# A change to a kernel

A Trainium2 kernel in raw Bass. Each change is traced through the code before it is run; then its result is given, and at the end why.

## The inputs

From the reference program:

~~~python
kernel_name = 'mk_decoder_postln_d1_seqx_r8_bb5d4b'
~~~

The reference program's inputs, by name, type and shape:

~~~text
x: float32 [32, 64, 512]
ctx_4096: float32 [32, 64, 512]
L0_attn_Win: float32 [64, 512]
L0_attn_bin: float32 [64]
L0_attn_ln1_w: float32 [4, 64]
L0_attn_ln1_b: float32 [4, 64]
L0_attn_phz_re: float32 [4, 64]
L0_attn_phz_im: float32 [4, 64]
L0_attn_lc_re: float32 [4, 64]
L0_attn_lc_im: float32 [4, 64]
L0_attn_sc_lin: float32 [4, 64]
L0_attn_ln2_w: float32 [4, 64]
L0_attn_ln2_b: float32 [4, 64]
L0_attn_W1: float32 [4, 256, 64]
L0_attn_b1: float32 [4, 256]
L0_attn_W2: float32 [4, 64, 256]
L0_attn_b2: float32 [4, 64]
L0_attn_lnl_w: float32 [64]
L0_attn_lnl_b: float32 [64]
L0_attn_Wout: float32 [512, 64]
L0_attn_bout: float32 [512]
L0_ffn_weight: float32 [512, 512]
L0_ffn_bias: float32 [512]
~~~

## The kernel

This version passes the check below. Parts that the changes do not touch are left out, as marked.

~~~python
from contextlib import ExitStack
import concourse.bass as bass
import numpy as np
from concourse import mybir
ALU = mybir.AluOpType
ACT = mybir.ActivationFunctionType
AX_X = mybir.AxisListType.X
F32 = mybir.dt.float32
BF16 = mybir.dt.bfloat16
I32 = mybir.dt.int32
P = 128
NB = 32
L = 64
V = 512
D = 64
F = 256
DEPTH = 4
EPS = 1e-5
ROWS = NB * L
PAIRS = ROWS // P
LAST = PAIRS - 1
# ... lines 22 to 24 left out
N = 512
VC = V // P
BLK = 32
NBLK = V // BLK
TOP = 8
NG = VC * 2
SETS = 4
WROW = PAIRS - VC
MAGIC = 1.5 * 2.0 ** 22
# ... lines 34 to 38 left out
def correlation_matrices():
# ... lines 40 to 49 left out
    last = np.eye(L)[L - 1:]
    y, x, corr, back = forms(2 * np.pi * np.arange(1, 32) / L)
    cy = np.concatenate([y, one, alt, last])
    xq = np.concatenate([x, one, alt, zero])
# ... lines 54 to 59 left out
    on = nback / 2
    def both(c, of=(0, 1)):
        m = np.zeros((P, P))
        for s in of:
# ... lines 64 to 75 left out
    mats = [both(ctx, (0,)), both(ctx, (1,)), diagonal(ny[HEAD:]), both(xq),
# ... lines 77 to 88 left out
CTX_RING = 4
SLOTS = 2 * DEPTH
LANE_BANK = (6, 7, 5, 4)
def context_lanes():
    lanes, used = {}, [0] * len(LANE_BANK)
    for t in range(PAIRS):
# ... lines 95 to 99 left out
class Chain:
    def __init__(self, eng, sem):
        self.eng, self.sem, self.n = eng, sem, 0
    def __call__(self, ins):
        ins.then_inc(self.sem, 1)
        self.n += 1
        return self.n
    def wait(self, mark):
        self.eng.wait_ge(self.sem, mark)
    def then_wait(self, ins):
        self.wait(self(ins))
def build(nc, xT, x, ctx_in, consts_in, winT, w1T, w2T, woutT, cols, wq_in, rows, out):
    with ExitStack() as stack:
        def sb(name, shape, dt=F32):
            return stack.enter_context(nc.sbuf_tensor(name, shape, dt))
        def sem(name):
            return stack.enter_context(nc.semaphore(name))
        ps = stack.enter_context(nc.psum_tensor("ps", [P, 8 * N], F32))
        def bank(b):
            return ps[:, b * N:(b + 1) * N]
        ctxf = sb("ctxf", [P, PAIRS * 3 * N])
        X = sb("X", [P, PAIRS * N])
        big = sb("big", [P, 16 * N])
        H = sb("H", [P, HC])
        consts = sb("consts", [P, NMAT * P])
        ident_bf = sb("ident_bf", [P, P], BF16)
        ctx_ring = sb("ctx_ring", [P, CTX_RING * N])
        win_sb = sb("win_sb", [P, VC * D])
        w1d = sb("w1d", [P, DEPTH * F])
        w2_all = sb("w2_all", [P, DEPTH * 2 * D])
        woz = sb("woz", [P, 2 * V])
        ones = sb("ones", [SPLIT, P], BF16)
        wqT = sb("wqT", [P, VC * V], BF16)
        rows_sb = sb("rows_sb", [P, 2 * V])
        raw = sb("raw", [P, NCOLS])
        tab = sb("tab", [P, DEPTH * T_LEN])
        bc = sb("bc", [P, 1 + 8 + VC])
        base = sb("base", [P, DEPTH + 1])
        sm = sb("sm", [P, 24 * DEPTH])
        eps = sb("eps", [P, 1])
        lnv = sb("lnv", [P, 3 * SETS * 8])
        m8 = sb("m8", [P, 2 * NG * TOP])
        e8 = sb("e8", [P, NG * TOP])
        w8 = sb("w8", [P, NG * TOP])
        den = sb("den", [P, 3 * NG])
        qs = sb("qs", [P, 2 * 2 * NBLK])
# ... lines 146 to 152 stand in the diff
        hid = [piece(k) for k in (3, 11, 12, 13)]
        hid_last = [piece(4 + q) for q in range(4)]
        U1, U2 = piece(6), piece(7)
        SQ_LAST, RS_LAST = piece(13), piece(6)
        SQ, RS, XN = ([piece(k), piece(8 + k)] for k in range(3))
        VB, MB = piece(14), piece(15)
        HB = [bank(b) for b in (4, 2, 0, 5)]
        HB_LAST = [bank(b) for b in (2, 4, 7, 3)]
        XC = [bank(3), bank(1)]
        PQ = piece(0, 2)
        CR = [piece(2 + k) for k in range(2)]
        REST, G, PART, WN, WT = (piece(4 + k) for k in range(5))
        part = ctxf[0:SPLIT, (3 * PAIRS - 2) * N:(3 * PAIRS - 1) * N].bitcast(BF16)
        bias3 = win_sb[0:SPLIT, :].bitcast(BF16)
        PW = [piece(9 + k) for k in range(3)]
        JUNK = [piece(12), piece(13), PART]
        def mat(k):
            return consts[:, k * P:(k + 1) * P]
        s_cols, s_consts, s_mats, s_win_in, s_w2_in, s_wout_in, s_rows, s_x, s_xlate, s_wq_in = (
            sem(n) for n in ("s_cols", "s_consts", "s_mats", "s_win_in", "s_w2_in", "s_wout_in", "s_rows", "s_x",
                             "s_xlate", "s_wq_in"))
        s_w1 = [sem(f"s_w1_{k}") for k in range(DEPTH)]
        s_cform = [sem(f"s_cform{k}") for k in range(len(LANE_BANK))]
        s_fe = [sem(f"s_fe{k}") for k in range(len(LANE_BANK))]
        s_xt = [sem(f"s_xt{k}") for k in range(4)]
        s_ctx = [sem(f"s_ctx{k}") for k in range(CTX_RING)]
        s_dve, s_actc, s_pool = sem("s_dve"), sem("s_actc"), sem("s_pool")
        (s_zero, s_eps, s_mag, s_tanh, s_winc, s_bc, s_idb, s_winmm, s_b1, s_base, s_b1sum, s_w1s, s_sq1, s_var1, s_rs1, s_xn1, s_silu, s_scan,
         s_xc, s_sq2, s_var2, s_rs2, s_xn2, s_w2c, s_hidmm, s_act, s_mlp, s_hn) = (
            sem(n) for n in ("s_zero", "s_eps", "s_mag", "s_tanh", "s_winc", "s_bc", "s_idb", "s_winmm", "s_b1",
                             "s_base", "s_b1sum", "s_w1s", "s_sq1", "s_var1", "s_rs1", "s_xn1", "s_silu", "s_scan", "s_xc", "s_sq2", "s_var2",
                             "s_rs2", "s_xn2", "s_w2c", "s_hidmm", "s_act", "s_mlp", "s_hn"))
        s_amax, s_scaled, s_magic, s_qd, s_qt, s_qe = (
            [sem(f"{n}_{k}") for k in "wx"]
            for n in ("s_amax", "s_scaled", "s_magic", "s_qd", "s_qt", "s_qe"))
        (s_xb, s_xblate, s_y, s_q, s_pq, s_c, s_ce, s_m8, s_d8, s_e8, s_den, s_l8, s_gs, s_g, s_mr, s_wn, s_wt, s_wte,
         s_w, s_pw, s_o, s_bias, s_f, s_r2, s_out, s_store, s_brow) = (
# ... lines 190 to 195 stand in the diff
            return t[bass.ts(k + g * (PAIRS // 2), P), :]
        def row(n):
            return X[:, bass.ts(n, N)]
        def column(l, k):
            at = l * T_LEN + T_VEC + k
            return tab[:, at:at + 1]
        def context_copied(eng, copy, t, f):
            lane, before = LANES[t, f]
            eng.wait_ge(s_cform[lane], before + 1)
            copy(ctxf[:, (3 * t + f) * N:(3 * t + f + 1) * N], bank(LANE_BANK[lane])).then_inc(s_fe[lane], 1)
        def stats(k, n):
            return lnv[:, (SETS * k + n % SETS) * 8:(SETS * k + n % SETS + 1) * 8]
        def here(n):
            return 0 <= n < PAIRS
        block = stack.enter_context(nc.Block())
        @block.sync
        def _(sp):
            sp.dma_start(raw[:, :], cols).then_inc(s_cols, 16)
            sp.dma_start(win_sb[:, :].rearrange("p (c d) -> p c d", c=VC),
                         winT.rearrange("(c p) d -> p c d", p=P)).then_inc(s_win_in, 16)
            sp.dma_start(consts[:, IDENT * P:], consts_in[:, IDENT * P:]).then_inc(s_mats, 16)
            sp.dma_start(rows_sb[0:SPLIT, V:2 * V], rows[V:2 * V].partition_broadcast(SPLIT)).then_inc(s_brow, 16)
            for cc in range(2):
                for g in range(2):
                    k = 2 * cc + g
                    sp.dma_start(piece(4 * k, 4).rearrange("p (c r) -> p c r", c=VC),
                                 xT.rearrange("(c p) r -> p c r", p=P)[:, :, g * HC + cc * N:g * HC + (cc + 1) * N]
                                 ).then_inc(s_xt[k], 16)
            sp.dma_start(consts[:, 0:IDENT * P], consts_in[:, 0:IDENT * P]).then_inc(s_consts, 16)
            for r in range(2):
                sp.dma_start(ctx_ring[:, r * N:(r + 1) * N], pair_rows(ctx_in, r // 2, r % 2)).then_inc(s_ctx[r], 16)
            sp.dma_start(w2_all[:, :].rearrange("p (l d) -> p l d", d=D),
                         w2T.rearrange("(l p) d -> p l d", p=P)).then_inc(s_w2_in, 16)
            def layer_weights(l):
                for g in range(2):
                    sp.dma_start(w1d[g * D:(g + 1) * D, l * F:(l + 1) * F],
                                 w1T[bass.ts(l, D), :]).then_inc(s_w1[l], 16)
            for l in range(DEPTH):
                layer_weights(l)
            sp.dma_start(X[:, WROW * N:].rearrange("p (t k) -> p t k", t=VC),
                         wq_in.rearrange("(t p) k -> p t k", p=P)).then_inc(s_wq_in, 16)
            for r in range(2, 4):
                sp.dma_start(ctx_ring[:, r * N:(r + 1) * N], pair_rows(ctx_in, r // 2, r % 2)).then_inc(s_ctx[r], 16)
            sp.wait_ge(s_zero, 1)
            for g in range(2):
                sp.dma_start(woz[g * D:(g + 1) * D, g * V:(g + 1) * V], woutT).then_inc(s_wout_in, 16)
            sp.dma_start(rows_sb[:, 0:V], rows[0:V].partition_broadcast(P)).then_inc(s_rows, 16)
            def load_x(k0, k1, s):
                for g in range(2):
                    sp.dma_start(X[:, :].rearrange("p (k g c) -> p k g c", g=2, c=V)[:, k0:k1, g, :],
                                 x[g * HC + k0 * P:g * HC + k1 * P, :].rearrange("(k p) c -> p k c", p=P)
                                 ).then_inc(s, 16)
            load_x(0, WROW // 2, s_x)
            def context_rows(t):
                for f in range(3):
                    lane, before = LANES[t - CTX_RING, f]
                    sp.wait_ge(s_cform[lane], before + 1)
                r = t % CTX_RING
                sp.dma_start(ctx_ring[:, r * N:(r + 1) * N], pair_rows(ctx_in, t // 2, t % 2)).then_inc(s_ctx[r], 16)
            for t in range(CTX_RING, PAIRS):
# ... lines 256 to 264 stand in the diff
            mm = nc.tensor.matmul
            pe.wait_ge(s_mats, 16)
            pe.wait_ge(s_cols, 16)
            mm(bank(2)[:, 0:DEPTH], mat(CENTER), raw[:, B2 * DEPTH:(B2 + 1) * DEPTH], start=True, stop=True)
            mm(bank(2)[:, DEPTH:DEPTH + 1], mat(CENTER), raw[:, BIN:BIN + 1], start=True, stop=True,
               ).then_inc(s_bc, 1)
            pe.wait_ge(s_winc, 1)
            for cc in range(2):
                for g in range(2):
                    pe.wait_ge(s_xt[2 * cc + g], 16)
                for c in range(VC):
                    if cc == 1 and c == 2:
                        pe.wait_ge(s_sq1, 1)
                        mm(bank(0), mat(MEAN), SQ[0], start=True, stop=True).then_inc(s_var1, 1)
                    for g in range(2):
                        last = mm(XC[cc][g * D:(g + 1) * D, :], win_sb[:, c * D:(c + 1) * D],
                                  piece(4 * (2 * cc + g) + c), start=(c == 0), stop=(c == VC - 1),
                                  skip_group_check=True)
                last.then_inc(s_winmm, 1)
            def context_form(t, f):
# ... lines 285 to 289 left out
                mm(bank(LANE_BANK[lane]), mat((CY_0, CY_1, CY_C)[f])[half, :], ctx_ring[half, r * N:(r + 1) * N],
# ... lines 291 to 300 left out
            def projection(n):
                if here(n):
                    pe.wait_ge(s_hn, 1 if n < PAIRS // 2 else 2)
                    if n == 0:
                        pe.wait_ge(s_wout_in, 32)
                    if n >= 1:
                        pe.wait_ge(s_sum[0], n)
                    mm(bank(0), H[:, n // 2 * P:(n // 2 + 1) * P], woz[:, n % 2 * V:(n % 2 + 1) * V],
                       start=True, stop=True).then_inc(s_y, 1)
            def query_forms(n):
                if here(n):
                    pe.wait_ge(s_ln[0], n + 1)
                    for b in range(2):
                        if n >= 3:
                            pe.wait_ge(s_pw, 3 * n - 7 + b)
                        elif n >= 1:
                            pe.wait_ge(s_pq, 2 * n - 1 + b)
                        half = slice(b * L, (b + 1) * L)
                        mm(bank(5 + b)[0:EVEN, :], mat(XQ_A)[half, 0:EVEN], row(n)[half, :], start=True, stop=True
                           ).then_inc(s_q, 1)
            def correlation(n):
                if here(n):
                    pe.wait_ge(s_pq, 2 * n + 2)
                    if n == 0:
                        pe.wait_ge(s_act, 4 * SLOTS)
                    if n >= 1:
                        pe.wait_ge(s_ce, n)
                    for j in range(VC):
                        for b in range(2):
                            last = mm(ps[:, 2 * N + j * P + b * L:2 * N + j * P + (b + 1) * L],
                                      PQ[0:EVEN, b * N + j * P:b * N + (j + 1) * P], mat(IC_E)[0:EVEN, 0:L],
                                      start=True, stop=True)
                    last.then_inc(s_c, 1)
            def weights_to_time(n):
                if here(n):
# ... lines 336 to 344 stand in the diff
                                                   WN[:, j * P:(j + 1) * P], mat(IDENT))
                    last.then_inc(s_wt, 1)
            def weight_rest_forms(n):
                if here(n):
                    pe.wait_ge(s_wte, n + 1)
                    if n == 0:
                        pe.wait_ge(s_act, 4 * SLOTS)
                    if n >= 1:
                        pe.wait_ge(s_pw, 3 * n - 2)
                    mm(bank(7), mat(XW_C), WT, start=True, stop=True).then_inc(s_w, 1)
            def weight_forms(n):
                if here(n):
                    for b in range(2):
                        pe.wait_ge(s_pq, min(2 * n + 5 + b, 2 * PAIRS))
                        half = slice(b * L, (b + 1) * L)
                        mm(bank(5 + b), mat(XW_A)[half, :], WT[half, :], start=True, stop=True).then_inc(s_w, 1)
            def out_rest(n):
                if here(n):
                    pe.wait_ge(s_pw, 3 * n + 1)
                    if n == 0:
                        pe.wait_ge(s_rs1, SLOTS + 2)
                    if n >= 1:
                        pe.wait_ge(s_sum[1], n)
                        pe.wait_ge(s_amax[1], n)
                    mm(bank(4), mat(OI_C), PW[0], start=True, stop=False, skip_group_check=True)
            def out_even(n):
                if here(n):
                    for b in range(2):
                        pe.wait_ge(s_pw, 3 * n + 2 + b)
# ... lines 374 to 389 stand in the diff
                        pe.wait_ge(s_qe[0], VC)
# ... lines 391 to 400 stand in the diff
                for j in range(k):
                    mm(bank(0), ident_bf[:, :], wqT[:, j % VC * V:(j % VC + 1) * V], start=True, stop=True)
            def mixed(m):
                o, l = 1 - m % 2, (m - 1) // 2
                hs = hid_last if m == SLOTS else hid
                for j in range(2):
# ... lines 407 to 413 stand in the diff
                last.then_inc(s_mlp, 1)
            def slot(m):
                s, o, l = m % 2, 1 - m % 2, (m - 1) // 2
                first, second, early = m < SLOTS, m >= 1, m == SLOTS
                hb = HB_LAST if early else HB
                if second:
                    pe.wait_ge(s_sq1, m + 1)
                    mm(bank(0), mat(MEAN), SQ[s], start=True, stop=True).then_inc(s_var1, 1)
                    pe.wait_ge(s_scan, m)
                    mm(XC[o], mat(CENTER), U1, start=False, stop=False, skip_group_check=True).then_inc(s_xc, 1)
                    context_rest(2 * m - 1)
                    if m == 1:
                        pe.wait_ge(s_b1sum, 1)
                    pe.wait_ge(s_sq2, m)
                    mm(bank(2), mat(MEAN), SQ[o], start=True, stop=True).then_inc(s_var2, 1)
                if m == 0:
# ... lines 430 to 433 left out
                if m == 0:
                    pe.wait_ge(s_base, 1)
                    for k in range(DEPTH):
                        pe.wait_ge(s_w1[k], 32)
                        for j in range(2):
                            at = 8 + 2 * k + j
                            last = mm(bank(2)[:, at:at + 1], w1d[0:D, k * F + j * P:k * F + (j + 1) * P],
                                      raw[0:D, LN2_B * DEPTH + k:LN2_B * DEPTH + k + 1], start=True, stop=True)
                    last.then_inc(s_b1, 1)
# ... lines 443 to 446 left out
                if second:
                    pe.wait_ge(s_w1s, l + 1)
                    pe.wait_ge(s_xn2, m)
                    for j in range(2):
                        for g in range(2):
# ... lines 452 to 454 left out
                            mm(hb[2 * j + g], w1d[g * D:(g + 1) * D, l * F + j * P:l * F + (j + 1) * P],
# ... lines 456 to 459 left out
                    context_pair(2 * m + 1)
                if second and not early:
                    if m == 1:
                        pe.wait_ge(s_w2c, 1)
                    mixed(m)
            for m in range(SLOTS + 1):
                slot(m)
            for t in range(1, PAIRS + 11):
                weights_to_time(t - 7)
                out_even(t - 8)
                weight_rest_forms(t - 7)
                weight_forms(t - 7)
                feed_forward(t - 10)
                if t == LAST + 7:
                    pe.wait_ge(s_sum[0], PAIRS)
                if LAST + 7 <= t < LAST + 10:
# ... lines 476 to 482 stand in the diff
                    pe.wait_ge(s_sq1, SLOTS + 2)
                    mm(bank(4), mat(MEAN), SQ_LAST, start=True, stop=True).then_inc(s_var1, 1)
                quantized_to_channels(t - 9)
                if LAST + 7 <= t < LAST + 10:
                    kept_busy(DRAIN_BUSY[t - LAST - 7][1])
                out_rest(t - 7)
                projection(t)
                if t == 2:
                    mixed(SLOTS)
        @block.scalar
        def _(act):
            a = nc.scalar.activation
            nc.scalar.preload_act_table_set("silu_and_others")
            act.wait_ge(s_mag, 1)
            a(sm[:, 4 * DEPTH:5 * DEPTH], sm[:, 3 * DEPTH:4 * DEPTH], ACT.Sqrt).then_inc(s_tanh, 1)
            act.wait_ge(s_mag, 2)
# ... lines 499 to 502 left out
            def copy(to, of):
                return a(to, of, ACT.Copy)
            squared, scaled_by = {}, {}
            def squares(k, n):
                if here(n):
                    st = stats(k, n)
                    act.wait_ge(s_sum[k], n + 1)
                    if n:
                        chain.wait(squared[k, n - 1])
                    squared[k, n] = chain(a(JUNK[k], row(n), ACT.Square, bias=st[:, 0:1], scale=-float(V),
                                         accum_out=st[:, 2:3]))
                    chain(nc.scalar.mul(st[:, 1:2], st[:, 0:1], -1.0 / V))
            def inverse_root(k, n):
                st = stats(k, n)
                chain.wait(squared[k, n])
                chain.then_wait(a(st[:, 3:4], st[:, 2:3], ACT.Ln, bias=eps[:, :], scale=1.0 / V ** 3))
                return a(st[:, 4:5], st[:, 3:4], ACT.Exp, scale=-0.5)
            def factors(k, n):
                if here(n):
                    st = stats(k, n)
                    chain.then_wait(inverse_root(k, n))
                    scaled_by[k, n] = chain(a(st[:, 5:6], st[:, 1:2], ACT.Copy, scale=st[:, 4:5]))
            def last_factors(n):
                if here(n):
                    inverse_root(2, n).then_inc(s_r2, 1)
            def normalise(k, n):
                if here(n):
                    st = stats(k, n)
                    chain.wait(scaled_by[k, n])
                    a(row(n), row(n), ACT.Identity, bias=st[:, 5:6], scale=st[:, 4:5]).then_inc(s_ln[k], 1)
            def corr_out(n):
                if here(n):
# ... lines 535 to 538 left out
                    a(CR[n % 2], bank(2), ACT.Copy).then_inc(s_ce, 1)
            def top_exponentials(n):
                if here(n):
                    act.wait_ge(s_d8, n + 1)
                    a(e8[:, :], e8[:, :], ACT.Exp).then_inc(s_e8, 1)
            def log_sum(n):
                if here(n):
                    act.wait_ge(s_den, n + 1)
                    if n >= 1:
                        act.wait_ge(s_gs, n)
                    a(den[:, NG:2 * NG], den[:, 0:NG], ACT.Ln).then_inc(s_l8, 1)
            def probabilities(n):
                if here(n):
                    act.wait_ge(s_gs, n + 1)
                    a(w8[:, :], w8[:, :], ACT.Exp).then_inc(s_g, 1)
                    a(G, G, ACT.Exp).then_inc(s_g, 1)
            def weights_out(n):
                if here(n):
                    act.wait_ge(s_wt, n + 1)
                    if n >= 1:
# ... lines 559 to 569 stand in the diff
                hb, hs = (HB_LAST, hid_last) if early else (HB, hid)
                if m < 2:
                    act.wait_ge(s_base, 1)
                    act.wait_ge(s_winmm, m + 1)
                else:
                    act.wait_ge(s_base, 2)
                    act.wait_ge(s_mlp, m - 1)
                a(SQ[s], XC[s], ACT.Square, bias=base[:, m // 2:m // 2 + 1]).then_inc(s_sq1, 1)
                if second:
                    context_copied(act, copy, 2 * m - 1, 0)
                act.wait_ge(s_var1, m + 1)
                chain.then_wait(a(RS[s], bank(0), ACT.Ln, bias=eps[:, :]))
                a(RS[s], RS[s], ACT.Exp, scale=-0.5).then_inc(s_rs1, 1)
                if second:
                    act.wait_ge(s_xc, m)
                    a(SQ[o], XC[o], ACT.Square, bias=base[:, l:l + 1]).then_inc(s_sq2, 1)
                    context_copied(act, copy, 2 * m - 1, 2)
                    act.wait_ge(s_var2, m)
                    chain.then_wait(a(RS[o], bank(2), ACT.Ln, bias=eps[:, :]))
# ... lines 589 to 606 left out
            def weight_channels(l):
                act.wait_ge(s_qt[0], l + 1)
                a(wqT[:, :].rearrange("p (c n) -> p c n", c=VC)[:, :, bass.ts(l, P)],
                  bank(4 if l == VC - 1 else 2).bitcast(BF16)[:, 0:V].rearrange("p (c n) -> p c n", c=VC), ACT.Copy).then_inc(s_qe[0], 1)
            for m in range(SLOTS + 1):
                slot(m)
            for t in range(PAIRS + 10):
                squares(0, t)
                corr_out(t - 3)
                if t == 3:
                    weight_channels(VC - 1)
# ... lines 618 to 631 left out
                if t == 4:
                    act.wait_ge(s_var1, SLOTS + 2)
                    chain.then_wait(a(RS_LAST, bank(4), ACT.Ln, bias=eps[:, :]))
                    a(RS_LAST, RS_LAST, ACT.Exp, scale=-0.5).then_inc(s_rs1, 1)
                probabilities(t - 3)
        @block.gpsimd
        def _(pool):
            g_ = nc.gpsimd
            chain = Chain(pool, s_pool)
            g_.memset(woz[:, :], 0.0).then_inc(s_zero, 1)
            g_.memset(ones[:, :], 1.0)
            chain.then_wait(g_.memset(ends[:, :].bitcast(F32), 2.0 ** 127))
            def blocks(ap):
                return ap.rearrange("p (b k) -> p b k", k=BLK)
            def scaled(which, src, par, count):
                pool.wait_ge(s_amax[which], count)
                top = qs[:, 2 * par * NBLK:(2 * par + 1) * NBLK]
                inverse = qs[:, (2 * par + 1) * NBLK:(2 * par + 2) * NBLK]
# ... lines 650 to 657 stand in the diff
                             rows_sb[:, 0:V].unsqueeze(1).broadcast_to([P, n1 - n0, V]), accum_op=ALU.add
                             ).then_inc(s, 16)
            def weights_rounded(l):
                chain.wait(weight_sum[l])
# ... lines 662 to 668 stand in the diff
                pool.wait_ge(s_xn1, m + 1)
                if m % 2 == 0:
                    if l >= 1:
                        weights_rounded(l - 1)
                        pool.wait_ge(s_qd[0], l)
                    scaled(0, row(WROW + l), l % 2, l + 1)
                else:
                    pool.wait_ge(s_magic[0], l + 1)
                    chain.then_wait(g_.tensor_scalar(VB, VB, 1.5, -1.5, ALU.min, ALU.max))
                    weight_sum[l] = chain(g_.tensor_tensor(VB, VB, MB, ALU.add))
            pool.wait_ge(s_base, 1)
            for l in range(DEPTH):
                add = g_.tensor_tensor(base[:, l + 1:l + 2], base[:, l:l + 1], column(l, B2), ALU.add)
                if l < DEPTH - 1:
                    chain.then_wait(add)
                else:
# ... lines 685 to 687 left out
            for l in range(DEPTH):
                g_.tensor_scalar(w1d[:, l * F:(l + 1) * F], w1d[:, l * F:(l + 1) * F],
# ... lines 690 to 696 left out
            pool.wait_ge(s_hn, 1)
            weights_rounded(VC - 1)
            pool.wait_ge(s_xlate, 32)
            add_bout(WROW, PAIRS, s_xblate)
# ... lines 701 to 704 left out
            def top_differences(n):
                if here(n):
# ... lines 707 to 709 left out
                    top = tops(n)
                    g_.tensor_tensor(groups(e8[:, :], TOP), top, top[:, :, 0:1].broadcast_to([P, NG, TOP]),
                                     ALU.subtract).then_inc(s_d8, 1)
            def differences(n):
                if here(n):
# ... lines 715 to 719 left out
                    top, sh = tops(n), den[:, 2 * NG:3 * NG].unsqueeze(2)
                    chain.then_wait(g_.tensor_tensor(sh, top[:, :, 0:1], den[:, NG:2 * NG].unsqueeze(2), ALU.add))
                    chain(g_.tensor_tensor(groups(w8[:, :], TOP), top, sh.broadcast_to([P, NG, TOP]), ALU.subtract))
                    g_.tensor_tensor(groups(G, L), groups(CR[n % 2], L), sh.broadcast_to([P, NG, L]),
                                     ALU.subtract).then_inc(s_gs, 1)
            def chosen(n):
                if here(n) and n < LAST:
                    pool.wait_ge(s_mr, n + 1)
                    if n >= 1:
                        pool.wait_ge(s_wt, n)
                    g_.tensor_tensor(WN, G, REST, ALU.subtract).then_inc(s_wn, 1)
            def clamped(n):
                if here(n) and n < LAST:
                    pool.wait_ge(s_magic[1], n + 1)
                    chain.then_wait(g_.tensor_scalar(VB, VB, 1.5, -1.5, ALU.min, ALU.max))
                    return chain(g_.tensor_tensor(VB, VB, MB, ALU.add))
            def rounded_off(n, mark):
# ... lines 737 to 745 stand in the diff
                    pool.wait_ge(s_r2, n + 1)
                    g_.tensor_scalar(row(n), row(n), st[:, 1:2], st[:, 4:5], ALU.add, ALU.mult).then_inc(s_out, 1)
            def block_scaled(n):
                if here(n) and n < LAST:
                    if n == 0:
                        pool.wait_ge(s_qd[0], VC)
                    else:
                        pool.wait_ge(s_qd[1], n)
                    scaled(1, row(n), n % 2, n + 1)
            for t in range(PAIRS + 8):
                block_scaled(t - 3)
                chosen(t - 1)
                top_differences(t)
                finished(t - 7)
                mark = clamped(t - 3)
                differences(t)
                rounded_off(t - 3, mark)
        @block.vector
        def _(dve):
            v_ = nc.vector
            tt, ts, stt = v_.tensor_tensor, v_.tensor_scalar, v_.scalar_tensor_tensor
# ... lines 767 to 776 left out
            def col(ap):
                return ap.unsqueeze(2)
# ... lines 779 to 782 left out
            do(ts(s_(2), s_(0), 0.0, None, ALU.is_equal))
            tt(s_(3), s_(0), s_(2), ALU.add).then_inc(s_mag, 1)
            dve.wait_ge(s_win_in, 16)
            wv = win_sb[:, :].rearrange("p (c d) -> p c d", c=VC)
            do(v_.tensor_reduce(bc[:, 9:9 + VC], wv, AX_X, ALU.add))
            do(ts(bc[:, 9:9 + VC], bc[:, 9:9 + VC], 1.0 / D, None, ALU.mult))
            tt(wv, wv, bc[:, 9:9 + VC].unsqueeze(2).broadcast_to([P, VC, D]), ALU.subtract).then_inc(s_winc, 1)
# ... lines 790 to 793 left out
            do(ts(s_(6), s_(6), 0.5, None, ALU.mult))
            ch(v_.reciprocal(s_(7), s_(6)))
            ch(tt(s_(8), vec(PHZ_RE), s_(2), ALU.add))
            do(ts(s_(11), s_(2), -1.0, 1.0, ALU.mult, ALU.add))
# ... lines 798 to 805 left out
            while m < L:
# ... lines 807 to 811 left out
                cm, nm = (col(s_(k)).broadcast_to([P, DEPTH, m]) for k in (12, 13))
# ... lines 813 to 821 left out
            scl = col(vec(SCL)).broadcast_to([P, DEPTH, L])
# ... lines 823 to 829 left out
            do(v_.tensor_copy(tb(T_R, L), col(s_(16)).broadcast_to([P, DEPTH, L])))
# ... lines 831 to 837 left out
            ch(v_.tensor_copy(tb(T_VEC + B2), col(bank(2)[:, 0:DEPTH])))
            ch.wait(ch.n)
            v_.tensor_copy(base[:, 0:1], bank(2)[:, DEPTH:DEPTH + 1]).then_inc(s_base, 1)
# ... lines 841 to 844 left out
            bias, b0, b1 = rows_sb[0:SPLIT, V:2 * V], part[:, 0:V], part[:, V:2 * V]
# ... lines 846 to 849 left out
            ch(ts(b0, b0, one_of(0), None, ALU.mult))
            ch(ts(b1, b1, one_of(1), None, ALU.mult))
            do(ts(bias, bias, one_of(2), None, ALU.mult))
            do(tt(b0, b0, b1, ALU.add))
            def bias_rows():
                dve.wait_ge(s_winmm, 2)
                tt(bias3[:, :], b0, bias, ALU.add).then_inc(s_bias, 1)
                v_.tensor_copy(ident_bf[:, :], mat(IDENT)).then_inc(s_idb, 1)
            def centred_weights():
# ... lines 859 to 861 left out
                do(ts(bc[:, 1:9], bc[:, 1:9], 1.0 / D, None, ALU.mult))
                tt(w2v, w2v, bc[:, 1:9].unsqueeze(2).broadcast_to([P, 8, D]), ALU.subtract).then_inc(s_w2c, 1)
            def blocks(ap):
                return ap.rearrange("p (b k) -> p b k", k=BLK)
            def scales(which, src, par, most):
                do(v_.tensor_reduce(most, blocks(src), AX_X, ALU.max, apply_absolute_value=True))
                ts(qs[:, 2 * par * NBLK:(2 * par + 1) * NBLK].bitcast(I32), most.bitcast(I32), 0x7F800000, None,
                   ALU.bitwise_and).then_inc(s_amax[which], 1)
            def magic(which, count):
                dve.wait_ge(s_scaled[which], count)
                do(ts(MB.bitcast(I32).rearrange("p (b k) -> p k b", k=BLK), VB.bitcast(I32).rearrange("p (b k) -> p k b", k=BLK),
                      0x7F800000, None, ALU.bitwise_and))
                ts(MB, MB, 0.25, MAGIC, ALU.max, ALU.mult).then_inc(s_magic[which], 1)
            def seqs(ap):
                return ap.rearrange("p (s t) -> p s t", t=L)
            def table(l, at):
                at += l * T_LEN
                return tab[:, at:at + L].unsqueeze(1).broadcast_to([P, SEQ // 2, L])
            def tables(l, at, n):
                at += l * T_LEN
                return (tab[:, at:at + 2 * n].rearrange("p (v t) -> p v t", v=2).unsqueeze(2)
                        .broadcast_to([P, 2, SEQ // 2, n]))
            VS, US = (piece(k, 2).rearrange("p (v s t) -> p v s t", v=2, t=L) for k in (4, 6))
            def residual(k, m, b):
                st = stats(k, m)
                stt(row(m), bank(b), 0.0, row(m), ALU.add, ALU.add, accum_out=st[:, 0:1]).then_inc(s_sum[k], 1)
            def attended(n):
                if here(n):
# ... lines 890 to 894 left out
            def crossed(n):
                if here(n):
# ... lines 897 to 900 left out
            def fed(n):
                if here(n):
                    dve.wait_ge(s_f, n + 1)
                    if n >= SETS:
                        dve.wait_ge(s_out, n - SETS + 1)
                    residual(2, n, 1)
            def query_products(n):
                if here(n):
                    for b in range(2):
# ... lines 910 to 912 left out
                        at = (3 * n + b) * N
                        tt(PQ[0:EVEN, b * N:(b + 1) * N], bank(5 + b)[0:EVEN, :], ctxf[0:EVEN, at:at + N], ALU.mult
                           ).then_inc(s_pq, 1)
            def largest(n):
                if here(n):
# ... lines 918 to 920 left out
                    top = m8[:, n % 2 * NG * TOP:(n % 2 + 1) * NG * TOP]
                    for g in range(NG):
                        last = v_.max(top[:, g * TOP:(g + 1) * TOP], CR[n % 2][:, g * L:(g + 1) * L])
                    last.then_inc(s_m8, 1)
            def top_sum(n):
                if here(n):
# ... lines 927 to 931 left out
            def without_largest(n):
                if here(n):
# ... lines 934 to 936 left out
                    for g in range(NG):
                        last = v_.match_replace(REST[:, g * L:(g + 1) * L], w8[:, g * TOP:(g + 1) * TOP],
                                                G[:, g * L:(g + 1) * L], 0.0)
                    last.then_inc(s_mr, 1)
            def weight_products(n):
                if here(n):
                    for b, (to, chunk) in enumerate(((7, 2), (5, 0), (6, 1))):
                        dve.wait_ge(s_w, 3 * n + b + 1)
                        if n >= 1:
                            dve.wait_ge(s_o, n)
                        at = (3 * n + chunk) * N
                        tt(PW[b], bank(to), ctxf[:, at:at + N], ALU.mult).then_inc(s_pw, 1)
            def block_scales(n):
                if here(n):
                    dve.wait_ge(s_ln[1], n + 1)
                    if n >= 2:
                        dve.wait_ge(s_qd[1], n - 1)
                    dve.wait_ge(s_sum[1], n + 1)
# ... lines 955 to 961 stand in the diff
                    dve.wait_ge(s_wt, n)
                    tt(WN, G, REST, ALU.subtract).then_inc(s_wn, 1)
            def last_quantized(n):
                if n == LAST:
                    vb, mb = H[:, 0:N], H[:, N:2 * N]
                    top, inverse = (qs[:, (2 * (n % 2) + k) * NBLK:(2 * (n % 2) + k + 1) * NBLK] for k in range(2))
                    dve.wait_ge(s_amax[1], n + 1)
                    do(tt(inverse.bitcast(I32), ends[:, :], top.bitcast(I32), ALU.subtract))
                    do(tt(blocks(vb), blocks(row(n)), inverse.unsqueeze(2).broadcast_to([P, NBLK, BLK]), ALU.mult))
                    do(ts(mb.bitcast(I32), vb.bitcast(I32), 0x7F800000, None, ALU.bitwise_and))
                    ch(ts(mb, mb, 0.25, MAGIC, ALU.max, ALU.mult))
# ... lines 973 to 981 stand in the diff
                do(stt(h, XC[s], base[:, DEPTH:DEPTH + 1], rs, ALU.add, ALU.mult))
                ts(h, h, raw[:, LNL_W:LNL_W + 1], raw[:, LNL_B:LNL_B + 1], ALU.mult, ALU.add).then_inc(s_hn, 1)
            def slot(m):
                s, o, l, lo = m % 2, 1 - m % 2, m // 2, (m - 1) // 2
                first, second, early = m < SLOTS, m >= 1, m == SLOTS
                rf = RS[s]
                if second:
                    context_copied(dve, v_.tensor_copy, 2 * m - 2, 1)
                if m == 1:
                    dve.wait_ge(s_b1, 1)
                    tt(tb(T_VEC + B1_0, 2), tb(T_VEC + B1_0, 2), bank(2)[:, 8:8 + 2 * DEPTH]
                       .rearrange("p (l j) -> p l j", j=2), ALU.add).then_inc(s_b1sum, 1)
                if first:
                    dve.wait_ge(s_base, 1 if m < 2 else 2)
                    dve.wait_ge(s_rs1, m + 1)
                    stt(XN[s], XC[s], base[:, l:l + 1], RS[s], ALU.add, ALU.mult).then_inc(s_xn1, 1)
# ... lines 998 to 1003 left out
                elif first and s == 0:
                    scales(0, row(WROW + l), l % 2, qa[:, :])
                elif first:
                    magic(0, l + 1)
# ... lines 1008 to 1011 left out
                if first and second:
                    context_copied(dve, v_.tensor_copy, 2 * m, 2)
                    context_copied(dve, v_.tensor_copy, 2 * m, 0)
                if first:
                    dve.wait_ge(s_silu, m + 1)
                    do(tt(VS, seqs(SQ[s]).unsqueeze(1).broadcast_to([P, 2, SEQ // 2, L]), tables(l, T_COS, L),
                          ALU.mult))
                    do(tt(VS[:, :, :, 0:1], VS[:, :, :, 0:1], tables(l, T_INIT, 1), ALU.add))
                    u1 = ch(v_.tensor_tensor_scan(U1, rf, piece(4), 0.0, ALU.mult, ALU.add))
                    u2 = ch(v_.tensor_tensor_scan(U2, rf, piece(5), 0.0, ALU.mult, ALU.add))
                    ch.wait(u1)
                    ch.wait(u2)
                    do(tt(US, US, tables(l, T_COSG, L), ALU.mult))
                    tt(U1, U1, U2, ALU.add).then_inc(s_scan, 1)
                if m == 0:
                    dve.wait_ge(s_wq_in, 16)
                    scales(0, row(WROW), 0, qa[:, :])
# ... lines 1029 to 1042 stand in the diff
                largest(t - 4)
                if t == 6:
                    last_norm(1, RS_LAST)
                rounding(t - 7)
                top_sum(t - 4)
                query_products(t - 3)
                crossed(t - 6)
def kernel(**inputs):
    import numpy as _np
    import concourse.bacc as _bacc
    from concourse import mybir as _mybir
    from concourse.bass_utils import run_bass_kernel_spmd as _run
    v = {k: _np.asarray(a) for k, a in inputs.items()}
    flat = v["x"].reshape(ROWS, V)
    def by_channel(name):
        a = v["L0_attn_" + name]
        return _np.tile(a.reshape(-1, D).T, (2, 1))
# ... lines 1060 to 1063 left out
    arrays = {
        "xT": flat.T,
        "x": flat,
        "ctx": v["ctx_4096"].reshape(ROWS, V),
# ... lines 1068 to 1080 left out
    out = nc.dram_tensor("out_0_dram", (ROWS, V), F32, kind="ExternalOutput").ap()
    build(nc, *args, out)
    r = _run(nc, [arrays], core_ids=[0])
    return r.results[0]["out_0_dram"].reshape(NB, L, V)
~~~

## The check

Each version is built for the chip and then run in the instruction-level simulator with its race detector on. The run must end, and the outputs must be finite and agree with the reference within bounds. A version can fail by a data race, a semaphore race, a deadlock, NaN or inf, wrong values, a read of memory that it has not written, or a refusal by the build. The simulator fills memory that was never written with NaN and refuses most reads of bytes that still belong to an earlier tile.

## Change 1, to the kernel above

~~~diff
--- before.py
+++ after.py
@@ -146,7 +146,8 @@
         qa = sb("qa", [P, NBLK])
         ends = sb("ends", [P, NBLK], I32)
         xq = sb("xq", [P, V], BF16)
-        xqT = ctx_ring[:, 0:N // 2].bitcast(BF16)
+        xqT = [ctx_ring[:, k * (N // 2):(k + 1) * (N // 2)].bitcast(BF16) for k in range(2)]
+        XQ = [xq[:, :], ctx_ring[:, N:N + N // 2].bitcast(BF16)]
         pw = ctxf[:, (3 * PAIRS - 1) * N:3 * PAIRS * N]
         def piece(k, n=1):
             return big[:, k * N:(k + n) * N]
@@ -190,6 +191,8 @@
             sem(n) for n in ("s_xb", "s_xblate", "s_y", "s_q", "s_pq", "s_c", "s_ce", "s_m8", "s_d8", "s_e8", "s_den",
                              "s_l8", "s_gs", "s_g", "s_mr", "s_wn", "s_wt", "s_wte", "s_w", "s_pw", "s_o", "s_bias",
                              "s_f", "s_r2", "s_out", "s_store", "s_brow"))
+        s_xqt = [sem(f"s_xqt{k}") for k in range(2)]
+        s_lastq = sem("s_lastq")
         s_sum = [sem(f"s_sum{k}") for k in range(3)]
         s_ln = [sem(f"s_ln{k}") for k in range(2)]
         def pair_rows(t, k, g):
@@ -256,9 +259,19 @@
                 context_rows(t)
             sp.wait_ge(s_scaled[0], VC)
             load_x(WROW // 2, PAIRS // 2, s_xlate)
-            for n in range(PAIRS):
-                sp.wait_ge(s_out, n + 1)
-                sp.dma_start(pair_rows(out, n // 2, n % 2), row(n)).then_inc(s_store, 16)
+            def quantized_to_channels(n):
+                if n < LAST:
+                    sp.wait_ge(s_qd[1], n + 1)
+                    if n >= 2:
+                        sp.wait_ge(s_f, n - 1)
+                    sp.dma_start_transpose(xqT[n % 2].rearrange('p (c t) -> p c t', c=VC), XQ[n % 2]).then_inc(s_xqt[n % 2], 16)
+            def stored(n):
+                if here(n):
+                    sp.wait_ge(s_out, n + 1)
+                    sp.dma_start(pair_rows(out, n // 2, n % 2), row(n)).then_inc(s_store, 16)
+            for n in range(PAIRS + 3):
+                quantized_to_channels(n)
+                stored(n - 3)
             sp.wait_ge(s_store, 16 * PAIRS)
         @block.tensor
         def _(pe):
@@ -336,9 +349,7 @@
                     pe.wait_ge(s_wn, n + 1)
                     if n == 0:
                         pe.wait_ge(s_act, 4 * SLOTS)
-                    if n >= 3:
-                        pe.wait_ge(s_qe[1], n - 2)
-                    elif n >= 1:
+                    if n >= 1:
                         pe.wait_ge(s_wte, n)
                     for j in range(VC):
                         last = nc.tensor.transpose(ps[:, 3 * N + j * P:3 * N + (j + 1) * P],
@@ -374,16 +385,17 @@
                         last = mm(bank(4)[b * L:(b + 1) * L, :], mat(OI_A)[:, 0:L], PW[1 + b], start=False,
                                   stop=True, skip_group_check=True)
                     last.then_inc(s_o, 1)
-            def transposes(which, count, to):
+            def transposes(which, count, to, of):
                 pe.wait_ge(s_qd[which], count)
                 dst = to.bitcast(BF16)
                 for c in range(VC):
-                    last = nc.tensor.transpose(dst[:, c * P:(c + 1) * P], xq[:, c * P:(c + 1) * P], ident_bf[:, :])
+                    last = nc.tensor.transpose(dst[:, c * P:(c + 1) * P], of[:, c * P:(c + 1) * P], ident_bf[:, :])
                 last.then_inc(s_qt[which], 1)
             def quantized_to_channels(n):
-                if here(n):
-                    pe.wait_ge(s_wte, min(n + 3, PAIRS))
-                    transposes(1, n + 1, bank(3))
+                if n == LAST:
+                    pe.wait_ge(s_wte, PAIRS)
+                    pe.wait_ge(s_lastq, 1)
+                    transposes(1, LAST, bank(3), XQ[n % 2])
             def feed_forward(n):
                 if here(n):
                     if n == 0:
@@ -391,10 +403,14 @@
                         pe.wait_ge(s_bias, 1)
                     if n >= 1:
                         pe.wait_ge(s_sum[2], n)
+                    pe.wait_ge(s_magic[1], min(n + 2, LAST))
                     mm(bank(1), ones[:, :], bias3[:, :], start=True, stop=False)
-                    pe.wait_ge(s_qe[1], n + 1)
+                    if n < LAST:
+                        pe.wait_ge(s_xqt[n % 2], 16 * (n // 2 + 1))
+                    else:
+                        pe.wait_ge(s_qe[1], 1)
                     for c in range(VC):
-                        last = mm(bank(1), xqT[:, c * P:(c + 1) * P], wqT[:, c * V:(c + 1) * V],
+                        last = mm(bank(1), xqT[n % 2][:, c * P:(c + 1) * P], wqT[:, c * V:(c + 1) * V],
                                   start=False, stop=(c == VC - 1))
                     last.then_inc(s_f, 1)
             def kept_busy(k):
@@ -407,7 +423,7 @@
                     pe.wait_ge(s_act, 4 * m - 2 + 2 * j)
                     if j == 1 and m in (3, 5, 7):
                         pe.wait_ge(s_idb, 1)
-                        transposes(0, l, bank(2))
+                        transposes(0, l, bank(2), XQ[0])
                     for g in range(2):
                         last = mm(XC[o][g * D:(g + 1) * D, :], w2_all[:, (2 * l + j) * D:(2 * l + j + 1) * D],
                                   hs[2 * j + g], start=False, stop=(j == 1), skip_group_check=True)
@@ -476,7 +492,7 @@
                     kept_busy(DRAIN_BUSY[t - LAST - 7][0])
                 correlation(t - 5)
                 if t == 5:
-                    transposes(0, VC, bank(4))
+                    transposes(0, VC, bank(4), XQ[0])
                 query_forms(t - 4)
                 if t == 5:
                     pe.wait_ge(s_qe[0], VC)
@@ -559,11 +575,10 @@
                         act.wait_ge(s_w, 3 * n)
                     a(WT, bank(3), ACT.Copy).then_inc(s_wte, 1)
             def quantized_out(n):
-                if here(n):
-                    act.wait_ge(s_qt[1], n + 1)
-                    if n >= 1:
-                        act.wait_ge(s_f, n)
-                    a(xqT, bank(3).bitcast(BF16)[:, 0:V], ACT.Copy).then_inc(s_qe[1], 1)
+                if n == LAST:
+                    act.wait_ge(s_qt[1], 1)
+                    act.wait_ge(s_f, n - 1)
+                    a(xqT[n % 2], bank(3).bitcast(BF16)[:, 0:V], ACT.Copy).then_inc(s_qe[1], 1)
             def slot(m):
                 s, o, l = m % 2, 1 - m % 2, (m - 1) // 2
                 first, second, early = m < SLOTS, m >= 1, m == SLOTS
@@ -650,8 +665,8 @@
                 chain.then_wait(g_.tensor_tensor(inverse.bitcast(I32), ends[:, :], top.bitcast(I32), ALU.subtract))
                 g_.tensor_tensor(blocks(VB), blocks(src), qs[:, (2 * par + 1) * NBLK:(2 * par + 2) * NBLK]
                                  .unsqueeze(2).broadcast_to([P, NBLK, BLK]), ALU.mult).then_inc(s_scaled[which], 1)
-            def dequantize(which, par):
-                g_.tensor_tensor(blocks(xq[:, :]), blocks(VB), qs[:, 2 * par * NBLK:(2 * par + 1) * NBLK].unsqueeze(2)
+            def dequantize(which, par, to):
+                g_.tensor_tensor(blocks(to), blocks(VB), qs[:, 2 * par * NBLK:(2 * par + 1) * NBLK].unsqueeze(2)
                                  .broadcast_to([P, NBLK, BLK]), ALU.mult).then_inc(s_qd[which], 1)
             def add_bout(n0, n1, s):
                 g_.dma_start(X[:, n0 * N:n1 * N].rearrange("p (n c) -> p n c", c=V),
@@ -662,7 +677,7 @@
                 chain.then_wait(g_.tensor_tensor(VB, VB, MB, ALU.subtract))
                 if l >= 1:
                     pool.wait_ge(s_qt[0], l)
-                dequantize(0, l % 2)
+                dequantize(0, l % 2, XQ[0])
             weight_sum = [0] * VC
             def slot(m):
                 l = m // 2
@@ -737,9 +752,9 @@
                 if here(n) and n < LAST:
                     chain.wait(mark)
                     chain.then_wait(g_.tensor_tensor(VB, VB, MB, ALU.subtract))
-                    if n >= 1:
-                        pool.wait_ge(s_qt[1], n)
-                    dequantize(1, n % 2)
+                    if n >= 2:
+                        pool.wait_ge(s_xqt[n % 2], 16 * (n // 2))
+                    dequantize(1, n % 2, XQ[n % 2])
             def finished(n):
                 if here(n):
                     st = stats(2, n)
@@ -955,7 +970,13 @@
                     scales(1, row(n), n % 2, bank(4)[:, 0:NBLK])
             def rounding(n):
                 if here(n) and n < LAST:
-                    magic(1, n + 1)
+                    dve.wait_ge(s_scaled[1], n + 1)
+                    if n == 0:
+                        dve.wait_ge(s_hn, 2)
+                    if n >= 2:
+                        dve.wait_ge(s_sum[2], n - 1)
+                    do(ts(bank(1).bitcast(I32), VB.bitcast(I32), 0x7F800000, None, ALU.bitwise_and))
+                    ts(MB, bank(1), 0.25, MAGIC, ALU.max, ALU.mult).then_inc(s_magic[1], 1)
             def last_chosen(n):
                 if n == LAST:
                     dve.wait_ge(s_mr, n + 1)
@@ -973,9 +994,9 @@
                     do(ts(vb, vb, 1.5, -1.5, ALU.min, ALU.max))
                     do(tt(vb, vb, mb, ALU.add))
                     do(tt(vb, vb, mb, ALU.subtract))
-                    dve.wait_ge(s_qt[1], n)
-                    tt(blocks(xq[:, :]), blocks(vb), top.unsqueeze(2).broadcast_to([P, NBLK, BLK]), ALU.mult
-                       ).then_inc(s_qd[1], 1)
+                    dve.wait_ge(s_xqt[n % 2], 16 * (n // 2))
+                    tt(blocks(XQ[n % 2]), blocks(vb), top.unsqueeze(2).broadcast_to([P, NBLK, BLK]), ALU.mult
+                       ).then_inc(s_lastq, 1)
             def last_norm(s, rs):
                 h = H[:, s * N:(s + 1) * N]
                 dve.wait_ge(s_rs1, SLOTS + s + 1)
@@ -1029,14 +1050,11 @@
                     centred_weights()
             for m in range(SLOTS + 1):
                 slot(m)
-            for t in range(PAIRS + 11):
-                if t != LAST + 8:
-                    fed(t - 10)
+            for t in range(PAIRS + 9):
                 attended(t)
                 weight_products(t - 6)
                 block_scales(t - 7)
-                if t == LAST + 7:
-                    fed(LAST - 2)
+                fed(t - 9)
                 last_quantized(t - 7)
                 without_largest(t - 5)
                 last_chosen(t - 5)
~~~

### Trace

1. Hunks in order.
- `xqT` becomes two halves of ctx_ring slot 0 (fp32 columns 0-255, 256-511). `XQ` is `xq` plus ctx_ring columns 512-767, in slot 1.
- New semaphores `s_xqt[0..1]`, `s_lastq`.
- SP: DMA transpose XQ[n%2] -> xqT[n%2], interleaved with the stores, which lag by 3.
- PE `weights_to_time`: the `s_qe[1]` wait on bank 3 goes, `s_wte >= n` for n>=1.
- PE `transposes` takes a source; `quantized_to_channels` only for LAST.
- PE `feed_forward`: adds `s_magic[1]`, and `s_xqt` or `s_qe[1]`; reads xqT[n%2].
- Weight transposes pass XQ[0] (two hunks).
- ACT `quantized_out` only for LAST.
- Pool `dequantize` takes a target; `rounded_off` waits on `s_xqt`.
- DVE `rounding` uses bank 1 as scratch; `last_quantized` increments `s_lastq`; `fed` moves to t-9 and the loop shortens to PAIRS+9.

2. Layout. One ring slot is 512 fp32. `ctx_ring[:, N:N + N // 2].bitcast(BF16)` is 512 bf16 at columns 512-767, and each xqT half is 512 bf16 too. The three ranges are disjoint. No SBUF tensor grows.

3. Who last used ring slots 0 and 1? Context pairs 12 and 13, loaded by SP and read by PE `context_form` in the slot phase. XQ[1] is first written by Pool `rounded_off(1)`, after `s_magic[1] >= 2`, which comes from DVE t=8. DVE has by then passed attended(8), fed by PE projection(8), after all PE slots. The forms are complete by PE's in-order completion. SP writes xqT[0] after `s_qd[1] >= 1`, which carries the same chain through `rounding(0)` at DVE t=7. The reuse is ordered.

4. Is xq (XQ[0]) free for dequantize(1,0)? The last weight transpose is on PE at t=5. `rounding(0)` on DVE at t=7 follows projection(7), issued later on PE, and Pool waits for `s_magic[1] >= 1`. Closed.

5. DMA transpose legality. It is issued on SP (HWDGE), has an SBUF destination, 2-byte type and 128 source partitions. xqT starts at ring offsets 0 and 1024 bytes. Output [128, 4, 128] with row c*128+p at [p,c] matches the old four PE transposes, `dst[:, c*P:(c+1)*P]`. The Trainium skill page on DMA warns about two transposing streams; every transpose here is on SP, so there is one stream. Exact placement of `xq` cannot be read from the printed lines; small tensors precede it.

6. `s_xqt` counts. Even n = 0..14 gives 8 DMAs, 128; odd n = 1..13 gives 7, 112. ff(0) waits [0]>=16, ff(1) [1]>=16, ff(7) [1]>=64, ff(14) [0]>=128. The DMA page of the Trainium skill says two in-flight DMAs on one semaphore can fill each other's count. Can DMA n and n+2 overlap? DMA n+2 waits `s_f >= n+1`, so ff(n) is finished, and ff(n) waited for all of DMA n. No overlap. The same wait frees xqT[n%2].

7. Source buffer reuse. dequantize(2) waits [0]>=16, DMA 0 landed; (3) waits [1]>=16; (14) waits [0]>=112, seven DMAs 0..12. LAST on DVE waits [1]>=112, DMA 13. Each old reader is finished before its bytes change.

8. LAST path. `s_qd[1]` now ends at 15: PE waits `transposes(1, LAST, ...)` = 15 plus `s_lastq >= 1`. block_scales(15) asks for 14. Pool block_scaled(14) asks for 14. ACT waits `s_qt[1] >= 1` and `s_f >= 14`, so ff(13), the last xqT[1] reader, is complete; ff(15) waits `s_qe[1] >= 1`, and PE reads xqT[1]. Bank 3: `s_wte >= 16` means WT's last copy has left it. With no other quantized use of bank 3, `s_wte >= n` alone is enough for `weights_to_time(n)`.

9. Bank 1, the riskiest new access. DVE writes it with int32, a 4-byte type as the PSUM page of the Trainium skill requires, from one SBUF input; the second op reads one PSUM input. Earlier use is XC[1]. `s_hn >= 2` at rounding(0) follows last_norm(1) at t=6, which followed ACT's square and root through `s_rs1`. First trips: rounding(0) t=7, rounding(1) t=8; ff(0) waits `s_magic[1] >= 2`. rounding(2) waits `s_sum[2] >= 1`, fed(0). ff(1) waits 3, i.e. rounding(2). Middle: ff(7) waits 9, rounding(8); rounding(9) waits `s_sum[2] >= 8`, fed(7). End: ff(13) waits 15, rounding(14), the last; ff(14) and ff(15) wait 15, still met. PE and DVE never share the bank at once, and the bias matmul with start=True stands after the wait.

10. VB and MB. The mask is elementwise, so dropping the `p k b` view changes no value. Pool clamps VB only after `s_magic[1]`, incremented after DVE's read of it. MB's previous Pool reader precedes `s_qd[1]`, required by block_scaled(n) before `s_scaled[1]`. Same numbers as before.

11. Does fed(n) one trip earlier close a cycle? fed(n) is at DVE t=n+9 and needs ff(n), PE t=n+10. PE first passes projection(n+9): attended(n+8). query_forms(n+5): `s_pw >= 3n+9`, weight_products(n+2), DVE n+8. weights_to_time(n+3): without_largest(n+3), n+8. weight_forms(n+3): `s_pq >= 2n+12`, query_products(n+5), n+8. out_rest(n+2): block_scales(n+1), n+8. Magic n+2: rounding(n+1), n+8. All precede DVE t=n+9. weight_products(n+3), before fed(n) in the trip, needs PE forms standing before ff(n).

12. SP order. q(n) stands behind stored(n-4), `s_out >= n-3`. Pool issues finished(n-4) at t=n+3, before rounded_off(n) in that trip. finished(n-4) depends on fed(n-4), DVE n+5. q(n) also waits for ff(n-2), PE n+8. Pool differences(n+3) needs top_sum(n+3), DVE n+7. No circular wait. fed(n) also waits `s_out >= n-3`, the same event.

13. Tail. fed(13) t=22, then last_quantized in the same trip; ff(13) at PE t=23 needs only magic 15 (DVE t=21) and fed(12). ff(14) and the last transposes are at PE t=24, fed(14) at DVE 23, ff(15) at PE 25, fed(15) at DVE 24, inside range(25). SP reaches stored(15) at n=18. ACT lines 618-631 are left out; the exact place of `quantized_out` there is unseen, but fewer trips wait in it and its LAST waits need nothing later on ACT.

14. Weighing. No fault was found in ordering, counts, layout or legality. The riskiest new access is the DVE scratch in bank 1; `pe.wait_ge(s_magic[1], min(n + 2, LAST))` together with `dve.wait_ge(s_sum[2], n - 1)` closes it. What remains open is the builder's handling of the SBUF-to-SBUF transpose and the unseen ACT order. The forecast is a pass.

Verdict before the run: it passes the check (chance of passing: 77 in 100).

### Result

The version passed the check.

## Why change 1 passed

A near version failed with a semaphore race:

~~~text
SemaphoreRace: DVE (I-4209) increments semaphore 168:s_qd_x from 15 to 16 and is not ordered after SP (I-195)'s wait for it >= 15, which can be met by Pool (I-2863) (incremented it to 15) and also by this update: on hardware the wait may pass after either.
~~~

From that version to this one:

~~~diff
--- before.py
+++ after.py
@@ -193,4 +193,5 @@
                              "s_f", "s_r2", "s_out", "s_store", "s_brow"))
         s_xqt = [sem(f"s_xqt{k}") for k in range(2)]
+        s_lastq = sem("s_lastq")
         s_sum = [sem(f"s_sum{k}") for k in range(3)]
         s_ln = [sem(f"s_ln{k}") for k in range(2)]
@@ -394,5 +395,6 @@
                 if n == LAST:
                     pe.wait_ge(s_wte, PAIRS)
-                    transposes(1, n + 1, bank(3), XQ[n % 2])
+                    pe.wait_ge(s_lastq, 1)
+                    transposes(1, LAST, bank(3), XQ[n % 2])
             def feed_forward(n):
                 if here(n):
@@ -995,5 +997,5 @@
                     dve.wait_ge(s_xqt[n % 2], 16 * (n // 2))
                     tt(blocks(XQ[n % 2]), blocks(vb), top.unsqueeze(2).broadcast_to([P, NBLK, BLK]), ALU.mult
-                       ).then_inc(s_qd[1], 1)
+                       ).then_inc(s_lastq, 1)
             def last_norm(s, rs):
                 h = H[:, s * N:(s + 1) * N]
~~~

The easiest place to break was the last quantized row. Every row before it is announced by Pool's `dequantize` on `s_qd[1]`, and SP's `quantized_to_channels(14)` waits for 15 of these before it transposes XQ[0]. The row for LAST is written by DVE.

In the near version DVE also ended with `.then_inc(s_qd[1], 1)`. Its wait `s_xqt[n % 2]` is for 112, which is DMA 13. That orders DVE after SP's wait for 14, not after its wait for 15, nor after Pool's increment to 15. If DVE's increment came while Pool stood at 14, SP would pass before Pool had written row 14. The message names this pair: DVE's step from 15 to 16 against SP's wait for >= 15. The rule behind the message: a wait must not be open to an increment by another engine that is ordered neither after the wait nor after the increments it counted.

Now DVE's `last_quantized` ends by incrementing `s_lastq`, not `s_qd[1]`, Pool alone brings `s_qd[1]` to 15, and PE waits for both: `pe.wait_ge(s_lastq, 1)`, and 15 inside `transposes(1, LAST, ...)`.

In the kernel before the change, DVE also incremented `s_qd[1]`, but first waited `dve.wait_ge(s_qt[1], n)` with n = 15. PE's fifteenth transposes, which had waited for 15, came before it. Moving the transposes to DMA with two `XQ` buffers, so that DVE waits only for DMA 13, removed that protection. No chip run is shown.

The trace in hindsight. The forecast was right. Step 8 decided it: "`s_qd[1]` now ends at 15" plus `s_lastq >= 1`. It did not ask why DVE needs its own semaphore, nor test SP's wait for 15 against a DVE increment, so the main risk is closed only in effect.

Step 13 is false in "ff(13) at PE t=23 needs only magic 15 (DVE t=21) and fed(12)": it also waits `s_xqt[1]` >= 16 * (13 // 2 + 1) = 112, DMA 13. Step 13's ACT placement rests on left-out lines, as it says.

The pass settles for build and simulator both doubts of step 14, the SBUF-to-SBUF transpose and the ACT order. It settles nothing about the chip.

To carry over. When a change moves a consumer from one engine to another, as here from PE transposes to SP DMAs, check whether each semaphore that two engines increment still has a wait ordering the second engine's increment after every earlier wait it could satisfy, or after the increments that such a wait counts.
